# Conditioned weight layer, masked multi-head attention, output projection with residual

A Trainium2 kernel in raw Bass, and a series of changes to it. Each change is traced through the code, then its result is given.

The kernel writes one program per engine by hand: Python loops walk over ticks, each `At` table says what an engine issues at a tick, and counted semaphores order the engines. Attention runs over 64 cells of four batches each; the tensor engine makes Q, K, scores in `SC` and value products in `PV2`, from high and low float32r halves. Probabilities are transposed by the vector engine, moved block by block by SP DMAs into `PT`, `PT2` or `xr[1]`, and split into high and low halves before the value products. GpSimd adds `AC` to `AT`, SP stores `AT` to `at_d`, and the output projection then runs first for one group of four batches and after that for 14 pairs built from seven products each. Many tiles are allocated over the bytes of others, such as `LATE` over `KH` and `KL`, so waits alone separate the old use from the new.

## The inputs

The reference program's inputs, by name, type and shape:

~~~text
x: float32 [32, 128, 1024]
itok_B_1_198: int32 [32]
cond_1: float32 [32, 1]
L0_cond_weights: float32 [200, 128, 128]
L1_cond_Wq: float32 [1024, 1024]
L1_cond_Wk: float32 [1024, 1024]
L1_cond_Wv: float32 [1024, 1024]
L1_cond_Wo: float32 [1024, 1024]
~~~

## The kernel

This version passes the check below. Parts that the changes do not touch are left out, as marked.

~~~python
from contextlib import ExitStack
import numpy as np
import concourse.bass as bass
from concourse import mybir
B, S, D, H, HD = 32, 128, 1024, 16, 64
GB = 4
NG = B // GB
T = GB * S
DC = D // 128
NC = 4
NW = 200
NEG = -3.0e38
NGRP = 2 * NG
STEPS = 64
PAIR = 28
NP = B // 2
T_SEV = 64
T_ATT = T_SEV + PAIR * (NP - 2)
T_END = T_ATT + NGRP * STEPS
N_OUT = GB * 2
T_PAIR = T_END + N_OUT * DC
NPAIR = (NG - 1) * GB // 2
T_OUT = T_PAIR + NPAIR * PAIR
TICK = 4
T_START = -14
GROUP = (7, 0, 1, 2, 3, 4, 5, 6, 6, 7, 0, 1, 2, 3, 4, 5)
class At:
    def __init__(self):
        self.due = {}
    def put(self, t, item):
        self.due.setdefault(round(t * TICK), []).append(item)
    def __call__(self, tick):
        return self.due.get(tick, ())
def cond_attention(nc, x, idx, cond, w0, wq, wk, wv, wo, mask_d, ident_d, out):
    f32, f32r, i32 = mybir.dt.float32, mybir.dt.float32r, mybir.dt.int32
    ACT, ALU, AX = mybir.ActivationFunctionType, mybir.AluOpType, mybir.AxisListType.X
    pe, act, dve, pool, sp = nc.tensor, nc.scalar, nc.vector, nc.gpsimd, nc.sync
    x1_d = nc.dram_tensor("x1_scratch", [B, 128, D], f32).ap()
    xth_d = nc.dram_tensor("xth_scratch", [NG, 128, DC * T], f32).ap()
    xtl_d = nc.dram_tensor("xtl_scratch", [NG, 128, DC * T], f32).ap()
    v_d = nc.dram_tensor("v_scratch", [2, NG, 128, GB * 512], f32).ap()
    wh_d = nc.dram_tensor("wh_scratch", [4, 128, DC * 512], f32).ap()
    wl_d = nc.dram_tensor("wl_scratch", [4, 128, DC * 512], f32).ap()
    at_d = nc.dram_tensor("at_scratch", [NG, 128, DC * T], f32).ap()
    woh_d = nc.dram_tensor("woh_scratch", [8, 128, 4 * 512], f32).ap()
    wol_d = nc.dram_tensor("wol_scratch", [8, 128, 4 * 512], f32).ap()
    with ExitStack() as ctx:
        def sb(name, shape, dt=f32, where=ctx):
            return where.enter_context(nc.sbuf_tensor("t_" + name, shape, dt))
        def pb(name):
            return ctx.enter_context(nc.psum_tensor("p_" + name, [128, 512], f32))
        def sem(name):
            return ctx.enter_context(nc.semaphore(name))
# ... lines 54 to 59 left out
        XH = [sb("XH0", [128, DC, T], f32r)]
        XL = [sb("XL0", [128, DC, T], f32r)]
        WSH, WSL = [None] * 7, [None] * 7
        def slot(n, where):
            WSH[n] = sb(f"WSH{n}", [128, 4, 512], f32r, where)
            WSL[n] = sb(f"WSL{n}", [128, 4, 512], f32r, where)
        with ExitStack() as early:
            for n in range(3):
                slot(n, early)
            with nc.sbuf_tensor("t_W0a", [128, DC, 512], f32) as tile:
                W0 = [tile]
            slot(3, early)
        WH, WL = [], []
# ... lines 73 to 75 left out
        with ExitStack() as early:
            slot(4, early)
            with nc.sbuf_tensor("t_W0b", [128, DC, 512], f32) as tile:
# ... lines 79 to 84 left out
        with nc.sbuf_tensor("t_Y1", [128, DC, 256], f32) as tile:
            Y1 = tile
        with nc.sbuf_tensor("t_VV0", [128, GB, 8, 128], f32r) as tile:
            VV = [tile]
        VH = [sb("VH0", [128, GB, 512], f32r)]
        with nc.sbuf_tensor("t_R1", [128, 2, D], f32) as tile:
            R1 = tile
        VL = [sb("VL0", [128, GB, 512], f32r)]
        with ExitStack() as early:
            SH = sb("SH", [128, 4, 512], f32r, early)
            SL = sb("SL", [128, 4, 512], f32r, early)
        with ExitStack() as early:
            BH = sb("BH", [128, 4, 512], f32r, early)
            BL = sb("BL", [128, 4, 512], f32r, early)
        with nc.sbuf_tensor("t_VV1", [128, GB, 8, 128], f32r) as tile:
# ... lines 100 to 102 left out
        with ExitStack() as early:
            XR = sb("XR", [128, DC, 256], f32, early)
            with nc.sbuf_tensor("t_TS1", [128, 4, 512], f32) as tile:
                TS = [None, tile]
            GA = sb("GA", [128, 3, 512], f32, early)
            SUM = sb("SUM", [128, 3, 512], f32, early)
            VR = sb("VR", [128, 4, 512], f32, early)
            with nc.sbuf_tensor("t_TS0", [128, 4, 512], f32) as tile:
                TS[0] = tile
            PR = [sb(f"PR{n}", [128, 512], f32, early) for n in range(2)]
            PRH = sb("PRH", [128, 512], f32r, early)
            PRL = sb("PRL", [128, 512], f32r, early)
            XT = [sb(f"XT{n}", [128, D], f32, early) for n in range(3)]
# ... lines 116 to 120 left out
        with nc.sbuf_tensor("t_VX", [128, GB, 512], f32) as tile:
            VX = tile
        WEH = sb("WEH", [128, 4, 512], f32r)
        with nc.sbuf_tensor("t_TB", [128, 4, 8, 32], f32) as tile:
            TB = tile
            with nc.sbuf_tensor("t_PT2", [128, GB, 256], f32) as tile:
                PT2 = tile
        WEL = sb("WEL", [128, 4, 512], f32r)
        PT = sb("PT", [128, GB, 256])
        xr = [sb(f"xr{n}", [128, D]) for n in range(2)]
        PP = sb("PP", [128, GB, 2, 128])
        with nc.sbuf_tensor("t_LATE", [128, 4, 512], f32) as tile:
            LATE = tile
        KH = sb("KH", [128, GB, 256], f32r)
        KL = sb("KL", [128, GB, 256], f32r)
        QH = sb("QH", [128, T], f32r)
        QL = sb("QL", [128, T], f32r)
        with nc.sbuf_tensor("t_PS", [128, 8, 2, 128], f32r) as tile:
            PS = tile
        PTH = sb("PTH", [128, GB, 256], f32r)
        PTL = sb("PTL", [128, GB, 256], f32r)
        AT = sb("AT", [128, 2, 2, 128])
        AC = sb("AC", [128, 2, 2, 128])
        with nc.sbuf_tensor("t_WR", [128, 2, 512], f32) as tile:
            WR = tile
        OH = sb("OH", [128, 512], f32r)
        OL = sb("OL", [128, 512], f32r)
        PJ = [pb(f"PJ{n}") for n in range(3)]
        SC = [pb("SC0"), pb("SC1")]
        PV2 = ctx.enter_context(nc.psum_tensor("p_PV", [128, 2, 512], f32))
        PV = [PV2[:, 0, :], PV2[:, 1, :]]
        LP = pb("LP")
# ... lines 153 to 206 left out
        def block(kind, item):
            bank_of[kind, item] = len(order) % 3
            before[kind, item] = order[-3] if len(order) >= 3 else None
            order.append((kind, item))
# ... lines 211 to 293 left out
        for p in range(2):
            X_store.put((27, 48)[p], p)
        def quiet(cell):
            return T_ATT + 16 * cell + 21 + 9.5
        p_load, p_split, W_load = At(), At(), At()
# ... lines 299 to 302 left out
        for m in range(16, 32):
            p_load.put(quiet(1) - 22 + 11 * (m - 16) if m < 18 else quiet(m - 16) + 2.5, m)
            p_split.put(quiet(m - 14), m)
        for t, item in ((-19.75, (0, 0)), (-11.75, (1, 0)), (-10.5, (0, 1)), (-4, (1, 1)), (3, (0, 2)), (10, (1, 2))):
            W_load.put(T_ATT + t, item)
        for j in range(NGRP):
            t0 = T_ATT + STEPS * j
            for c in range(NC):
                n = 4 * j + c
                for i, kind in enumerate("qk"):
                    block(kind, n)
                    for d in range(DC):
                        step_at.put(t0 + 16 * c + 8 * i + d, (kind, n, d))
                done = t0 + 16 * c + 8
                late = 2.5 if n else 0
                q_ev.put(done + late, n)
# ... lines 319 to 325 left out
                    sc_at.put(a + k, GB * n + u)
                    mask_at.put(a + 1 + 2 * k, GB * n + u)
                    exp_at.put(a + (2, 3, 4, 5)[u], GB * n + u)
                move_at.put(a + 10, n)
                for k in range(2):
                    P = 2 * n + k
                    recip_at.put(a + 4 + 2 * k, P)
                    norm_at.put(a + 4.25 + 2 * k, P)
                    turn_at.put(a + 7.5 + 1.5 * k, P)
                    last = n == 4 * NGRP - 1
                    half_at.put(a + (20 if last else 25.25) + 0.5 * k, P)
                    ptl_at.put(a + (20.75 if last else 26) + 1.5 * k, P)
                    v = a + (25.25 + 3.25 * k if last else 29 + 4.5 * k)
                    own = v + (1.75 if n >= 4 * NGRP - 2 else (1.75, 8.5)[k])
                    for z in range(2):
                        pv_at.put(v, 2 * P + z)
                    other_at.put(v + 0.75, P)
                    own_at.put(own, P)
                    at_at.put(own + 1.25, P)
            if j and j != NG:
                for i in range(8):
                    X_load.put(t0 - STEPS + (12 + 5 * i if j == 1 else 24 + 4 * i if j == NG + 1 else (1, 6, 17, 22, 33, 38, 49, 54)[i]), (j, i))
            for k in range(2):
                V_load.put(t0 + (-11, 2.75)[k] if j == 0 else t0 - STEPS + (28 if j == 1 else 10), (j, k))
            for u in range(GB):
                v_split.put(t0 + (17, 19, 27.75, 28.75)[u] if j == 0 else t0 - STEPS + 51.75 + u + 14 * (u // 2), (j, u))
        t = T_ATT + STEPS * (NG - 1)
        for d, item in ((57, (2, 1)), (57.25, (2, 2)), (64.5, (3, 1)), (70, (3, 2)), (100, (2, 0)), (104, (3, 0))):
            W_load.put(t + d, item)
        W1_load = At()
        W1_load.put(t + 3, 0)
        for b in range(GB):
            t = T_END - STEPS + 4 + 16 * b
            y_load.put(t, b)
            y_high.put(t + 10, b)
            y_low.put(t + 11.5, b)
        turns = [(b, half) for half in (1, 0) for b in range(GB)]
        x1_load = At()
        for o in range(N_OUT):
            x1_load.put(T_END + 4 * o if o < 4 else T_END + 8 * o - 20, o)
        O_PLACE = (0, 1, 2, 3, 0, 1, 3, 2)
        O_load, O_add, O_split, O_fetch = At(), At(), At(), At()
        def O_cell(m):
            return quiet(19 + 5 * m // 4)
        for c in range(4):
            for place, k in ((0, 6), (1, 5), (3, 7), (2, 7)):
                O_load.put(O_cell(8 * (c - 1) + k) + 2 if c else quiet(17) + 3, (c, place))
            for k in range(8):
                O_split.put(O_cell(8 * c + k), (c, k))
                if k >= 4:
                    O_add.put(O_cell(8 * c + k) - 6, (c, k))
        for k, t in ((1, T_END - 22), (3, T_END - 34), (0, T_END - 7), (2, T_END + 2),
                     (6, T_END + 11), (5, T_END + 19), (4, T_END + 31), (7, T_END + 43)):
            O_fetch.put(t, (k, 0))
            O_fetch.put(t + 3, (k, 1))
        yp_load, xp_load, S_add, A_high, A_low, R_at, f_at, c_at, x_at, o_store = (At() for _ in range(10))
        for q in range(NPAIR):
            t = T_PAIR + PAIR * q
            early = t - PAIR
            yp_load.put(T_END + (24, 34)[q] if q < 2 else t - PAIR - 8, q)
            xp_load.put(t + 5 if q == 0 else t - PAIR + 8, q)
            for i in range(4):
                S_add.put(early + (1, 3, 7, 12)[i], (q, i))
            for i in range(7):
                A_high.put(early + (1, 2, 3, 5.5, 6.5, 10, 15)[i], (q, i))
                A_low.put(early + (2, 3, 4, 6.5, 7.5, 11, 16.5)[i], (q, i))
                R_at.put(t + 4 * i, (q, i))
# ... lines 393 to 401 left out
        def four(tile):
            return tile.rearrange("p (k s) -> p k s", k=4)
        def x_slot(bb):
            return 3 if bb == 3 else bb % 3
        def x_tile(bb):
            if bb == 3:
                return XR[:, 0:4, :].rearrange("p d s -> p (d s)")
            return XT[x_slot(bb)][:]
        def x_uses(bb):
            return sum(x_slot(k) == x_slot(bb) for k in range(bb + 1))
        def x_prior(bb):
            return max((k for k in range(bb) if x_slot(k) == x_slot(bb)), default=None)
        def x1_stores(z):
            return sum(x_slot(k) == z for k in range(B))
        XHP, XLP = ([t[:].rearrange("p d t -> p (d t)").rearrange("p (b d t) -> p b d t", b=2, d=DC) for t in ts] for ts in (XH, XL))
        def x_place(tile, bb, chunks):
            return tile[0][:, bb % GB // 2, chunks, bb % 2 * 128:bb % 2 * 128 + 128]
        def x_chunk(tile, z, d):
            return tile[z][:, :, d, :]
        opening_banks = [LP, PV[1], SC[1], PV[0], SC[0]]
        def l0_bank(bb, h):
            return opening_banks[(2 * bb + h) % 5] if bb < GB else (LP, PV[1])[h]
        def l0_bank_before(bb, h):
            i = 2 * bb + h
            if bb < GB:
                return i - 4 if i >= 5 else 0
            return 2 * GB if bb == GB else i - 1
        def wv_load(wi):
            return wi if wi < DC else DC + (wi - DC) // 2
        def wv_tile(wi):
            half, d = divmod(wi, DC)
            k, d = divmod(d, 4)
            high, low = ((WSH[(0, 2)[k]], WSL[(0, 2)[k]]) if half == 0 else (BH, BL) if k == 0 else (WSH[6], WSL[6]))
            return high[:, d, :], low[:, d, :]
        def raw_wv(c):
            return [TS[c % 2][:, n, :] for n in range(4)]
        T_PLACE = (0, 1, 3, 2)
        T_SLOT = (4, 3, 1, 5)
        def raw_x(p, b, k):
            return XR[:, 4 * k:4 * k + 4, b * 128:(b + 1) * 128]
        def x_sum(i):
            return (four(SUM[:, 0, :]), four(SUM[:, 1, :]), raw_x(0, 1, 0), four(SUM[:, 2, :]))[i]
        S_ORDER = (1, 2, 0, 3)
        def v_operand(p, i):
            if i in (0, 2, 5):
                k, b = {0: (0, 0), 2: (1, 0), 5: (1, 1)}[i]
                return tuple(x_place(t, 2 * p + b, slice(4 * k, 4 * k + 4)) for t in (XHP, XLP))
            s = S_ORDER[{1: 0, 3: 1, 4: 2, 6: 3}[i]]
            return four(SH[:, s, :]), four(SL[:, s, :])
        def v_bank(p, i):
            which = (0, 1, 0, 1, 2, 1, 2)[i]
            return (SC[0], SC[1], PV[0])[which] if p % 2 else PJ[which]
        def v_piece(n):
            if n < 2 * GB:
                return n % GB, n // GB
            p, i = divmod(n - 2 * GB, 4)
            b, half = ((0, 0), (1, 1), (1, 0), (0, 1))[i]
            return 2 * (p + 2) + b, half
        def v_slot(n):
            return VR[:, n % 4, :]
        def x_at_(j):
            return j % 2 if j < NG else (j + 1) % 2
        OPERAND = (0, 4, 1, 5, 3, 2, 6)
        def batches(q):
            b0 = GB * GROUP[NG + 1 + q // 2] + 2 * (q % 2)
            return b0, b0 + 1
        def operand(q, i):
            if q % 2:
                halves = XH[1][:, i, :], XL[1][:, i, :]
            elif i < 4:
                halves = VH[1][:, i, :], VL[1][:, i, :]
            elif i < 6:
                halves = tuple(t[:, 2 * (i - 4):2 * (i - 4) + 2, :].rearrange("p u s -> p (u s)") for t in (PTH, PTL))
            else:
                halves = QH[:], QL[:]
            return tuple(four(h) for h in halves)
        def turned(n):
            return TB[:] if n < 58 else WR[:].rearrange("p a (b c) -> p (a b) c", b=2).rearrange("p j (u q) -> p j u q", u=8)
        def p_tile(n):
            return PT if n % 2 == 0 else PT2 if n < 58 else xr[1][:].rearrange("p (i q) -> p i q", i=4)
        def v_high(tile, u):
            return tile[:, u].rearrange("p (a b) (c e) -> p a (b c) e", b=2, c=2)[:, :, 0:4:3, :]
        def v_low(tile, u):
            return tile[:, u].rearrange("p (a b) (c e) -> p a (b c) e", b=2, c=2)[:, :, 1:3, :]
        def by_heads(rows):
            return rows.rearrange("p (a b e) -> p a b e", a=4, b=2)
        def p_half(P, low):
            u = 4 * (P % 2)
            return PS[:, u:u + 4, low, :].rearrange("p u (i q) -> p u i q", i=4)
        def p_raw(P):
            u = 4 * (P % 2)
            return p_tile(P // 2)[:].rearrange("p i (u q) -> p u i q", u=8)[:, u:u + 4]
        def w_sum(i):
            return wo_tile((0, 6, 2, 5, 4, 7, 3)[i])
        def p_bank(q, i):
            which = (0, 1, 0, 1, 2, 1, 2)[i]
            return PJ[which] if q % 2 else (LP, SC[0], SC[1])[which]
        def y_half(q, k):
            if q % 2:
                return Y1[:, 4 * k:4 * k + 4, :].rearrange("p d (b s) -> p d b s", b=2)
            return (PP[:].rearrange("p u h k -> p (u h k)"), PT[:].rearrange("p u k -> p (u k)"))[k].rearrange("p (d b s) -> p d b s", d=4, b=2)
        def sums(i):
            return (WR[:, 0, :], WR[:, 1, :], None, AT[:].rearrange("p k u s -> p (k u s)"))[i].rearrange("p (d s) -> p d s", d=4)
        def raw_operand(q, i):
            if i < 3:
                b, k = ((0, 0), (0, 1), (1, 1))[i]
                return y_half(q, k)[:, :, b, :]
            if i == 5:
                return y_half(q, 0)[:, :, 1, :]
            return sums(i - 3)
        def x1_half(q, b, half):
            tile = R1[:, b, :] if q % 2 else xr[b][:]
            return tile[:, half * 512:(half + 1) * 512]
        def out_tile(o):
            return LATE[:, o % 4, :] if o % 4 >= 2 else xr[0][:, 512 * (o % 2):512 * (o % 2) + 512]
        def wo_rows(place):
            return xr[place // 2][:, 512 * (place % 2):512 * (place % 2) + 512]
        def wo_tile(k):
            tiles, half = {0: ((WH[0], WL[0]), 0), 1: ((VH[0], VL[0]), 0), 2: ((WH[0], WL[0]), 1), 3: ((WEH, WEL), 0),
                           4: ((WH[1], WL[1]), 0), 5: ((XH[0], XL[0]), 0), 6: ((WH[1], WL[1]), 1), 7: ((XH[0], XL[0]), 1)}[k]
            return tuple(t[:, 4 * half:4 * half + 4, :] for t in tiles)
        def qk_piece(m):
            if m < 16:
                return PR[m % 2][:], PRH[:], PRL[:]
            return xr[m % 2][:, 0:512], OH[:], OL[:]
        def y_piece(y):
            return xr[0][:].rearrange("p (d s) -> p d s", d=DC)
        def loads_of(j):
            return sum(x_at_(k) == x_at_(j) for k in range(1, j + 1) if k != NG)
        def pe_wait_bank(kind, item):
            old = before[kind, item]
            if old is None:
                return
            kind, i = old
# ... lines 536 to 541 left out
            else:
                pe.wait_ge(dve_out, i + 1)
        def three(bank, lh, ll, rh, rl, first, last, goes_on=False):
            pe.matmul(bank, lh, rh, start=first, stop=False, skip_group_check=goes_on)
            pe.matmul(bank, lh, rl, start=False, stop=False, skip_group_check=goes_on)
            return pe.matmul(bank, ll, rh, start=False, stop=last, skip_group_check=goes_on)
        def pe_plain_v(n, d):
            half, b = divmod(n, GB)
            if d == 0:
                pe_wait_bank("v", n)
            if b == 0:
                pe.wait_ge(dve_w, 8 * half + d + 1)
            if half == 0 and d % 4 == 0:
                pe.wait_ge(dve_X, 2 * b + d // 4 + 1)
            wh_, wl_ = wv_tile(8 * half + d)
            mm = three(PJ[bank_of["v", n]][:], x_place(XHP, b, d), x_place(XLP, b, d), wh_, wl_, d == 0, d == DC - 1)
            if d == DC - 1:
                mm.then_inc(pe_v, 1)
        def pe_step(kind, item, d):
            if kind == "v":
                pe_plain_v(item, d)
                return
            j, c = divmod(item, NC)
            n = 0 if kind == "q" else 1
            if d == 0:
# ... lines 567 to 612 left out
        def pe_v_step(p, i, d):
            if d == 0:
                pe_v_wait(p, i)
            lh, ll = v_operand(p, i)
            mm = three(v_bank(p, i)[:], lh[:, d], ll[:, d], WSH[i][:, d, :], WSL[i][:, d, :], i in (0, 1, 4) and d == 0, d == 3, i in (2, 3, 5, 6))
            if d == 3:
                mm.then_inc(pe_P, 1)
        def pe_scores(U):
            n, u = divmod(U, GB)
            cols = slice(u * 128, (u + 1) * 128)
            if u == 0:
                pe.wait_ge(dve_k, 2 * n + 2)
            if U == 0:
                pe.wait_ge(act_v, 2 * GB + NP - 2)
                pe.wait_ge(dve_g, 5 * (NP - 2))
            z = u // 2
            three(SC[z][:, 256 * (u % 2):256 * (u % 2) + 256], QH[:, cols], QL[:, cols], KH[:, u, :], KL[:, u, :], True, True).then_inc(pe_sc, 1)
        def pe_values(U):
            n, u, z = U // GB, U % GB, U % 2
            j, c = divmod(n, NC)
            P = U // 2
            if z == 0:
                pe.wait_ge(pool_pt, P + 1)
                if c == 0:
                    pe.wait_ge(pool_vl, GB * j + u + 2)
# ... lines 638 to 658 left out
        def pe_l0_b(bb, h):
            bank = l0_bank(bb, h)
            pe.wait_ge(act_x1, 2 * bb + h + 1)
            if bb == 0 and h == 0:
                pe.wait_ge(l_ident, 16)
            for k in range(4):
                tt = h * 4 + k
                mm = pe.transpose(bank[:, k * 128:(k + 1) * 128], x_tile(bb)[:, tt * 128:(tt + 1) * 128], ident[:])
            mm.then_inc(pe_b, 1)
# ... lines 668 to 702 left out
        def pe_zeros(n):
            pe.wait_ge(pool_z, 1)
            for _ in range(n):
                pe.matmul(PJ[2][:], PRL[:, 0:128], PRL[:], start=True, stop=True)
# ... lines 707 to 728 left out
        def act_x_halves(bb, h):
            act.wait_ge(l_x[x_slot(bb)], 16 * x_uses(bb))
            if bb:
                act.wait_ge(pe_a, 2 * bb + h - 1)
            act.activation(xh[h][:], x_tile(bb)[:, h * 512:(h + 1) * 512], ACT.Copy).then_inc(act_xh, 1)
# ... lines 734 to 753 left out
        def act_sum_high(p, i):
            k, s = p - 2, S_ORDER[i]
            act.wait_ge(pool_Z, 4 * k + s + 1)
            if k == 0:
                act.wait_ge(pe_v, 8)
            else:
                act.wait_ge(pe_P, 7 * (k - 1) + (1, 3, 4, 6)[i] + 1)
            act.activation(four(SH[:, s, :]), x_sum(s), ACT.Copy).then_inc(act_S, 1)
        def act_v_out(n):
            if n < 2 * GB:
                bank = PJ[bank_of["v", n]]
                act.wait_ge(pe_v, n + 1)
            else:
                k = (n - 2 * GB) // 4
                bank = v_bank(k + 2, 0)
                act.wait_ge(pe_P, 7 * k + 3)
            if n >= 4:
                act.wait_ge(s_V[n % 4], 16 * (n // 4))
            act.activation(v_slot(n), bank[:], ACT.Copy).then_inc(act_v, 1)
        def act_program():
            for tick in range(T_START * TICK, (T_OUT + 4) * TICK):
# ... lines 775 to 812 left out
                for m in p_split(tick):
                    raw, high, low = qk_piece(m)
                    act.wait_ge(l_p[m % 2], 16 * (m // 2 + 1))
                    if m:
                        act.wait_ge(s_p, 32 * m)
                    act.activation(high, raw, ACT.Copy).then_inc(act_p, 1)
                for n in kh_ev(tick):
                    act.wait_ge(pe_k, n + 1)
                    if n:
                        act.wait_ge(pe_sc, 4 * n)
                    else:
                        act.wait_ge(pool_z, 3)
                    pj = PJ[bank_of["k", n]][:].rearrange("p (b s) -> p b s", b=GB)
                    for h in range(2):
                        r = slice(64 * h, 64 * h + 64)
                        act.activation(KH[r, :, 128 * h:128 * h + 128], pj[r], ACT.Copy).then_inc(act_k, 1)
                for n in q_ev(tick):
                    act.wait_ge(pe_q, n + 1)
                    if n:
                        act.wait_ge(pe_sc, 4 * n)
                    else:
                        for z in range(3):
# ... lines 835 to 848 left out
                for P in other_at(tick):
                    k = P % 2
                    act.wait_ge(pe_pv, 2 * P + 2)
                    if P >= 2:
                        act.wait_ge(pool_at, P - 1)
                    act.activation(AC[0:64, k], PV2[64:128, :, 0:128], ACT.Copy).then_inc(act_c, 1)
                    act.activation(AC[64:128, k], PV2[0:64, :, 256:384], ACT.Copy).then_inc(act_c, 1)
                for y in y_high(tick):
                    act.wait_ge(l_y, 16 * (y + 1))
                    act.wait_ge(pe_k, 4 * (NGRP - 1))
                    act.activation(XH[1][:, :, y * 128:(y + 1) * 128], y_piece(y), ACT.Copy).then_inc(act_Y, 1)
                for c, k in O_split(tick):
# ... lines 861 to 882 left out
                for q in f_at(tick):
# ... lines 884 to 887 left out
                    else:
                        act.wait_ge(pe_sc, GB * 64)
                    act.activation(LATE[:, 0, :], p_bank(q, 0)[:], ACT.Copy).then_inc(act_f, 1)
        def dve_turn(P):
            n, k = divmod(P, 2)
            dve.wait_ge(pool_n, P + 1)
            if n == 0:
                dve.wait_ge(dve_g, 5 * (NP - 2))
            elif n == 58:
                dve.wait_ge(s_O, 32 * 32)
            elif k == 0:
                dve.wait_ge(l_P, 160 * n)
            pp = PP[:, 2 * k:2 * k + 2].rearrange("p u h (j c) -> p j (u h) c", j=4)
            dve.transpose(turned(n)[:, :, 4 * k:4 * k + 4, :], pp).then_inc(dve_t, 1)
# ... lines 902 to 935 left out
        def dve_program():
# ... lines 937 to 942 left out
            for tick in range(T_START * TICK, (T_OUT + 4) * TICK):
# ... lines 944 to 959 left out
                for wi in w_low(tick):
                    high, low = wv_tile(wi)
                    dve.wait_ge(act_w, wi + 1)
                    dve.tensor_tensor(low, W0[wi // 8][:, wi % 8, :], high.bitcast(f32), ALU.subtract).then_inc(dve_w, 1)
                for c, i in T_add(tick):
                    left, right = ((1, 0), (3, 1), (3, 0), (2, 3))[i]
# ... lines 966 to 971 left out
                for c, i in T_low(tick):
                    dve.wait_ge(act_T, 4 * c + i + 1)
                    high, low = WSH[T_SLOT[i]][:, c, :], WSL[T_SLOT[i]][:, c, :]
                    dve.tensor_tensor(low, raw_wv(c)[T_PLACE[i]], high.bitcast(f32), ALU.subtract).then_inc(dve_TL, 1)
                for m in p_split(tick - TICK):
                    raw, high, low = qk_piece(m)
                    dve.wait_ge(act_p, m + 1)
                    dve.tensor_tensor(low, raw, high.bitcast(f32), ALU.subtract).then_inc(dve_p, 1)
                for n in kl_ev(tick):
                    pj = PJ[bank_of["k", n]][:].rearrange("p (b s) -> p b s", b=GB)
# ... lines 982 to 988 left out
                for U in mask_at(tick):
                    n, u = divmod(U, GB)
                    bb = GROUP[n // NC] * GB + u
                    if n and u == 0:
                        dve.wait_ge(dve_t, 2 * n)
                    dve.wait_ge(pe_sc, GB * n + 2 * (u // 2) + 2)
                    if U == 0:
                        dve.wait_ge(l_mask, 16)
# ... lines 997 to 1010 left out
                for P in own_at(tick):
# ... lines 1012 to 1015 left out
                    for h in range(2):
                        r = slice(64 * h, 64 * h + 64)
                        both = PV2[r, :, 256 * h:256 * h + 256].rearrange("p u (a q) -> p u q a", a=2)
                        dve.tensor_reduce(AT[r, k], both, AX, ALU.add).then_inc(dve_M, 1)
                for y in y_low(tick):
                    cols = slice(y * 128, (y + 1) * 128)
# ... lines 1022 to 1030 left out
                    dve.wait_ge(act_A, 7 * q + i + 1)
                    ah, al = operand(q, i)
                    dve.tensor_tensor(al, raw_operand(q, i), ah.bitcast(f32), ALU.subtract).then_inc(dve_A, 1)
                for q, i in c_at(tick):
                    dve.wait_ge(pe_R, 7 * q + i + 2)
                    bank = p_bank(q, i + 1)[:]
                    if i == 0:
                        dve.wait_ge(act_f, q + 1)
                        if q:
                            dve.wait_ge(pool_x, 3 * q)
                        dve.tensor_tensor(LATE[:, 1, :], bank, LATE[:, 0, :], ALU.add).then_inc(dve_c, 1)
                    elif i == 2:
                        if q == 0:
                            dve.wait_ge(s_out[2], 32)
                        dve.tensor_tensor(LATE[:, 2, :], bank, LATE[:, 0, :], ALU.add).then_inc(dve_c, 1)
                    else:
                        b, half = {1: (0, 0), 3: (1, 1), 4: (1, 0), 5: (0, 1)}[i]
                        if i == 1:
                            dve.wait_ge(l_xp[q % 2], 32 * (q // 2 + 1))
                        else:
                            dve.wait_ge(pool_x, 3 * q + {3: 3, 4: 1, 5: 2}[i])
                        dve.tensor_tensor(x1_half(q, b, half), bank, x1_half(q, b, half), ALU.add).then_inc(dve_c, 1)
                if T_END * TICK <= tick < T_PAIR * TICK and tick % (DC * TICK) == DC * TICK - 1:
                    o = (tick - T_END * TICK) // (DC * TICK)
                    dve.wait_ge(pe_o, o + 1)
                    dve.wait_ge(l_x1[o % 4], 16 * (o // 4 + 1))
# ... lines 1057 to 1078 left out
        def pool_program():
            pool.memset(PRL[:].bitcast(f32), 0.0).then_inc(pool_z, 1)
            for tick in range(T_START * TICK, (T_OUT + 4) * TICK):
                if tick == (T_ATT - 20) * TICK:
                    pool.wait_ge(pe_b, 64)
                    pool.wait_ge(s_p, 32 * 16)
                    for z in range(3):
                        pool.wait_ge(s_x1[z], 16 * x1_stores(z))
                    pool.memset(KH[:].bitcast(f32), 0.0).then_inc(pool_z, 1)
                    pool.memset(KL[:].bitcast(f32), 0.0).then_inc(pool_z, 1)
                if tick == (T_ATT - 8) * TICK:
                    pool.wait_ge(dve_S, 4 * (NP - 2))
                    pool.memset(PT[:], 0.0).then_inc(pool_z, 1)
                    pool.wait_ge(dve_g, 5 * (NP - 2))
                    pool.memset(PT2[:], 0.0).then_inc(pool_z, 1)
                if tick == (T_END - 76) * TICK:
                    pool.wait_ge(dve_O, 32)
                    pool.memset(xr[1][:], 0.0).then_inc(pool_z, 1)
                for bb in l0_wi(tick):
                    pool.wait_ge(l_w0[bb % 4], 16 * (bb // 4 + 1))
# ... lines 1099 to 1120 left out
                for P in ptl_at(tick):
                    pool.wait_ge(act_pt, P + 1)
                    pool.tensor_tensor(p_half(P, 1), p_raw(P), p_half(P, 0).bitcast(f32), ALU.subtract).then_inc(pool_pt, 1)
                for P in at_at(tick):
                    pool.wait_ge(dve_M, 2 * P + 2)
                    pool.tensor_tensor(AT[:, P % 2], AT[:, P % 2], AC[:, P % 2], ALU.add).then_inc(pool_at, 1)
                for c, k in O_add(tick):
                    left, right = ((1, 0), (3, 1), (3, 0), (2, 3))[k - 4]
# ... lines 1129 to 1151 left out
                for q, i in x_at(tick):
# ... lines 1153 to 1156 left out
                    else:
                        pool.wait_ge(dve_c, 6 * q + (1, 3)[i - 1])
                    pool.tensor_tensor(x1_half(q, b, half), x1_half(q, b, half), LATE[:, i, :], ALU.add).then_inc(pool_x, 1)
        def sp_load_x(bb):
            old = x_prior(bb)
            if old is not None:
                sp.wait_ge(pe_b, 2 * old + 2)
                sp.wait_ge(s_x1[x_slot(bb)], 16 * (x_uses(bb) - 1))
            sp.dma_start(x_tile(bb), x[bb]).then_inc(l_x[x_slot(bb)], 16)
        def sp_load_w0(bb):
            z = bb % 4
            if bb == 0:
                sp.wait_ge(dve_ix, 3)
            if bb >= 4:
                sp.wait_ge(pool_wl, bb - 3)
            r = sp.value_load(ix2[0:1, bb:bb + 1], min_val=0, max_val=NW - 1)
            sp.dma_start(wr[z][:], w0[bass.ds(r, 1), :, :].rearrange("o c d -> (o c) d")).then_inc(l_w0[z], 16)
        def sp_load_wv(wi):
            half, d = divmod(wi, DC)
            sp.dma_start(W0[half][:, d, :], wv[d * 128:(d + 1) * 128, half * 512:(half + 1) * 512]).then_inc(l_wv[wv_load(wi)], 16)
        def sp_load_sums(c):
            if c >= 2:
                sp.wait_ge(dve_TL, 4 * (c - 1))
            for place in range(4):
                r0, c0 = 512 * (place // 2) + 128 * c, 512 * (place % 2)
                sp.dma_start(raw_wv(c)[place], wv[r0:r0 + 128, c0:c0 + 512]).then_inc(l_T[c % 2], 16)
        def sp_store_X(p):
            g, b = divmod(p, 2)
            sp.wait_ge(dve_X, 4 * p + 4)
            for tile, to in ((XHP, xth_d), (XLP, xtl_d)):
                src = tile[0][:, b].bitcast(f32).rearrange("p d t -> p (d t)")
                sp.dma_start(to[g][:, 2048 * b:2048 * b + 2048], src).then_inc(s_xt[b], 16)
        def sp_store_v(n):
            bb, half = v_piece(n)
            g, b = divmod(bb, GB)
            k, i = divmod(n - 2 * GB, 4)
            if n < 2 * GB:
                sp.wait_ge(act_v, n + 1)
            elif i == 0:
                sp.wait_ge(act_v, 2 * GB + k + 1)
            else:
                sp.wait_ge(dve_g, 5 * k + i + 2)
            sp.dma_start(v_d[half][g][:, b * 512:(b + 1) * 512], v_slot(n)).then_inc(s_V[n % 4], 16)
        def sp_load_qk(m):
            half, which = divmod(m // 8, 2)
            d = m % 8
            if m == 0:
                sp.wait_ge(dve_TL, 16)
            elif m == 16:
                for n in range(4):
                    sp.wait_ge(s_V[n], 16 * 16)
            elif m not in (1, 17):
                sp.wait_ge(dve_p, m - 1)
            sp.dma_start(qk_piece(m)[0], (wq, wk)[which][d * 128:(d + 1) * 128, half * 512:(half + 1) * 512]).then_inc(l_p[m % 2], 16)
        def sp_store_qk(m):
            cols = slice(m % 8 * 512, m % 8 * 512 + 512)
            raw, high, low = qk_piece(m)
            sp.wait_ge(act_p, m + 1)
            sp.dma_start(wh_d[m // 8][:, cols], high.bitcast(f32)).then_inc(s_p, 16)
            sp.wait_ge(dve_p, m + 1)
            sp.dma_start(wl_d[m // 8][:, cols], low.bitcast(f32)).then_inc(s_p, 16)
        def qk_half(n, low, cols):
            return (wh_d, wl_d)[low][n].rearrange("p (d e) -> p d e", d=DC)[:, :, cols]
# ... lines 1220 to 1232 left out
        def sp_load_W1():
            sp.wait_ge(s_p, 32 * 32)
            sp.wait_ge(pe_k, 4 * (NG - 1))
            for n in range(2):
                for low in range(2):
                    to = (XH[0], XL[0])[low][:, :, 128 * n:128 * n + 128].bitcast(f32)
                    sp.dma_start(to, qk_half(2 + n, low, slice(0, 128))).then_inc(l_W1, 16)
# ... lines 1240 to 1252 left out
        def sp_load_V(j, k):
            if j == 0:
                sp.wait_ge(dve_S, 4 * (NP - 2))
                for n in range(4):
                    sp.wait_ge(s_V[n], 16 * (15 + k))
            else:
                sp.wait_ge(pool_vl, GB * j)
            cols = slice(1024 * k, 1024 * k + 1024)
            sp.dma_start(VX[:, 2 * k:2 * k + 2, :].rearrange("p u e -> p (u e)"), v_d[j // NG][GROUP[j]][:, cols]).then_inc(l_V[k], 16)
        def sp_load_x1(o):
            b, half = turns[o]
            if o < 4:
                sp.wait_ge(dve_Y, GB)
                for z in range(3):
                    sp.wait_ge(s_x1[z], 16 * x1_stores(z))
                if o >= 2:
                    sp.wait_ge(pe_sc, GB * 64)
            else:
                sp.wait_ge(s_out[o % 4], 16)
            sp.dma_start(out_tile(o), x1_d[GROUP[NG] * GB + b][:, half * 512:(half + 1) * 512]).then_inc(l_x1[o % 4], 16)
        def sp_wait_at(rounds):
            for k in range(2):
                sp.wait_ge(s_at[k], 16 * NC * rounds)
        def sp_move_p(n):
            sp.wait_ge(dve_t, 2 * n + 2)
            if n == 0:
                sp.wait_ge(pool_z, 5)
            elif n >= 2:
                sp.wait_ge(pool_pt, 2 * n - 2)
            if n == 59:
                sp.wait_ge(pool_z, 6)
            for i in range(4):
                for j in range(i + 1):
                    src = turned(n)[32 * i:32 * i + 32, j].rearrange("a u q -> a (u q)")
                    sp.dma_start(p_tile(n)[32 * j:32 * j + 32, i, :], src).then_inc(l_P, 16)
        def sp_load_y(y):
            if y == 0:
                sp.wait_ge(dve_O, 32)
                sp_wait_at(NG + 1)
            else:
                sp.wait_ge(dve_Y, y)
            src = at_d[GROUP[NG]].rearrange("p (d t) -> p d t", d=DC)[:, :, y * 128:(y + 1) * 128]
            sp.dma_start(y_piece(y), src).then_inc(l_y, 16)
        def sp_load_wo_rows(c, place):
            if c == 0 and place == 0:
                sp.wait_ge(dve_p, 32)
            elif c:
                sp.wait_ge(dve_O, 8 * (c - 1) + (5, 6, 8, 7)[place])
                if place in (0, 3):
                    sp.wait_ge(pool_T, 4 * (c - 1) + (3 if place == 0 else 4))
            r0, c0 = 512 * (place // 2) + 128 * c, 512 * (place % 2)
            sp.dma_start(wo_rows(place), wo[r0:r0 + 128, c0:c0 + 512]).then_inc(l_rows[place], 16)
        def sp_store_wo(c, k):
            m, cols = 8 * c + k, slice(c * 512, (c + 1) * 512)
            sp.wait_ge(act_O, m + 1)
            sp.dma_start(woh_d[k][:, cols], OH[:].bitcast(f32)).then_inc(s_O, 16)
            sp.wait_ge(dve_O, m + 1)
            sp.dma_start(wol_d[k][:, cols], OL[:].bitcast(f32)).then_inc(s_O, 16)
        def sp_load_wo(k, low):
            if k == 3 and not low:
                sp.wait_ge(s_O, 32 * 32)
                sp.wait_ge(pool_vl, GB * NGRP)
            if k == 1:
                sp.wait_ge(pe_pv, 16 * (NGRP - 1))
            elif k in (0, 2):
                sp.wait_ge(pe_q, 64)
            elif k != 3:
                sp.wait_ge(pe_k, 64)
            sp.dma_start(wo_tile(k)[low].bitcast(f32).rearrange("p d e -> p (d e)"), (woh_d, wol_d)[low][k]).then_inc(l_O[k], 16)
        def sp_load_pair(q):
            g, b = divmod(batches(q)[0], GB)
            if q == 0:
                sp.wait_ge(pool_pt, 2 * 64)
            elif q == 1:
                sp.wait_ge(pe_o, GB)
# ... lines 1328 to 1335 left out
        def sp_load_pair_x1(q):
            if q == 0:
                for n in range(4):
                    sp.wait_ge(s_out[n], 16 * 2)
            elif q == 1:
                sp.wait_ge(pe_o, GB)
            else:
                sp.wait_ge(s_op[q % 2], 64 * (q // 2))
            for k, bb in enumerate(batches(q)):
                tile = R1[:, k, :] if q % 2 else xr[k][:]
                sp.dma_start(tile, x1_d[bb]).then_inc(l_xp[q % 2], 16)
        def sp_program():
# ... lines 1348 to 1365 left out
            for tick in range(T_START * TICK, (T_OUT + 4) * TICK):
# ... lines 1367 to 1397 left out
                for P in at_at(tick):
# ... lines 1399 to 1401 left out
                    sp.wait_ge(pool_at, P + 1)
                    sp.dma_start(at_d[GROUP[j]][:, t0:t0 + 256], AT[:, k].rearrange("p u s -> p (u s)")).then_inc(s_at[k], 16)
                for y in y_load(tick):
                    sp_load_y(y)
# ... lines 1406 to 1421 left out
                if T_END * TICK <= tick < T_PAIR * TICK and tick % (DC * TICK) == DC * TICK - 1:
                    o = (tick - T_END * TICK) // (DC * TICK)
                    b, half = turns[o]
                    sp.wait_ge(dve_out, o + 1)
                    sp.dma_start(out[GROUP[NG] * GB + b][:, half * 512:(half + 1) * 512], out_tile(o)).then_inc(s_out[o % 4], 16)
            for n in range(4):
                sp.wait_ge(s_out[n], 16 * 2)
            sp.wait_ge(s_op[0], 64 * 7)
            sp.wait_ge(s_op[1], 64 * 7)
            sp_wait_at(NGRP)
        sp_program()
        pool_program()
# ... lines 1434 to 1436 left out
_OUT = ((B, S, D), "float32")
def kernel(x, itok_B_1_198, cond_1, L0_cond_weights, L1_cond_Wq, L1_cond_Wk, L1_cond_Wv, L1_cond_Wo):
# ... lines 1439 to 1455 left out
    args = [nc.dram_tensor(n, a.shape, mybir.dt.from_np(a.dtype), kind="ExternalInput").ap() for n, a in arrays.items()]
    out = nc.dram_tensor("out", _OUT[0], mybir.dt.from_np(np.dtype(_OUT[1])), kind="ExternalOutput").ap()
# ... lines 1458 to 1461 left out
~~~

## The check

Each version is built for the chip and then run in the instruction-level simulator with its race detector on. The run must end, and the outputs must be finite and agree with the reference within bounds. A version can fail by a data race (a PSUM bank conflict among them), a semaphore race, a deadlock, NaN or inf, wrong values, a read of memory that it has not written, or a refusal by the build. The simulator fills memory that was never written with NaN and refuses most reads of bytes that still belong to an earlier tile.

## Change 1, to the kernel above

~~~diff
--- before.py
+++ after.py
@@ -459,6 +459,11 @@
             return 2 * (p + 2) + b, half
         def v_slot(n):
             return VR[:, n % 4, :]
+        def w_columns(tile):
+            return tile[:].rearrange("p d e -> p (d e)").rearrange("p (c d e) -> p c d e", c=NC, d=DC)
+        def first_columns(tile, n):
+            flat = tile[0][:].rearrange("p d t -> p (d t)")
+            return flat[:, 1024 * n:1024 * n + 1024].rearrange("p (d e) -> p d e", d=DC)
         def x_at_(j):
             return j % 2 if j < NG else (j + 1) % 2
         OPERAND = (0, 4, 1, 5, 3, 2, 6)
@@ -491,6 +496,10 @@
         def p_raw(P):
             u = 4 * (P % 2)
             return p_tile(P // 2)[:].rearrange("p i (u q) -> p u i q", u=8)[:, u:u + 4]
+        def at_tile(P):
+            if P < 2 * (4 * NGRP - 1):
+                return AT[:, P % 2]
+            return LATE[:, P % 2, 0:256].rearrange("p (u q) -> p u q", u=2)
         def w_sum(i):
             return wo_tile((0, 6, 2, 5, 4, 7, 3)[i])
         def p_bank(q, i):
@@ -501,7 +510,7 @@
                 return Y1[:, 4 * k:4 * k + 4, :].rearrange("p d (b s) -> p d b s", b=2)
             return (PP[:].rearrange("p u h k -> p (u h k)"), PT[:].rearrange("p u k -> p (u k)"))[k].rearrange("p (d b s) -> p d b s", d=4, b=2)
         def sums(i):
-            return (WR[:, 0, :], WR[:, 1, :], None, AT[:].rearrange("p k u s -> p (k u s)"))[i].rearrange("p (d s) -> p d s", d=4)
+            return (WR[:, 0, :], WR[:, 1, :], None, AC[:].rearrange("p k u s -> p (k u s)"))[i].rearrange("p (d s) -> p d s", d=4)
         def raw_operand(q, i):
             if i < 3:
                 b, k = ((0, 0), (0, 1), (1, 1))[i]
@@ -520,6 +529,8 @@
             tiles, half = {0: ((WH[0], WL[0]), 0), 1: ((VH[0], VL[0]), 0), 2: ((WH[0], WL[0]), 1), 3: ((WEH, WEL), 0),
                            4: ((WH[1], WL[1]), 0), 5: ((XH[0], XL[0]), 0), 6: ((WH[1], WL[1]), 1), 7: ((XH[0], XL[0]), 1)}[k]
             return tuple(t[:, 4 * half:4 * half + 4, :] for t in tiles)
+        def wo_half(k, low):
+            return wo_tile(k)[low].bitcast(f32).rearrange("p d e -> p (d e)")
         def qk_piece(m):
             if m < 16:
                 return PR[m % 2][:], PRH[:], PRL[:]
~~~

The change adds the helpers `w_columns`, `first_columns`, `at_tile` and `wo_half`, and makes entry 3 of `sums` a view of `AC` instead of `AT`. Two things are to be checked: whether the last `other_at` writes and `at_at` reads of `AC` are finished before a pair's sum is written there, and whether the four added helpers leave every issued instruction as it was.

`AC[:, k]` is written by the scalar engine at `other_at` and read by GpSimd at `at_at`, in the add into `AT[:, P % 2]` that increments `pool_at`. The last two, P = 126 and 127, bring `pool_at` to 127 and 128. SP stores `AT[:, k]` only after `sp.wait_ge(pool_at, P + 1)`. In the kernel above, which passes, the first pair's sum overwrites both halves of `AT`, so its waits already place it behind those two stores, and therefore behind `pool_at` 128. The diff changes no wait. The same sum, now written to `AC`, follows both reads of `AC` and the scalar writes that they consume. `AC` has the shape of `AT`, [128, 2, 2, 128], so the view keeps its 512 columns, and `raw_operand` reads the sum through the same `sums(3)`.

The four helpers appear in the diff only as `def` lines, and a `def` issues nothing. The add and the store still name `AT`, and `sp_load_wo` still names `wo_tile(k)[low]`. Only the tile behind `sums(3)` differs.

Verdict: it passes the check.

Result: the version passed the check.

## Change 2, to the kernel above

This one passes the check and is taken as given; a later change starts from it.

~~~diff
--- before.py
+++ after.py
@@ -346,9 +346,9 @@
                 for i in range(8):
                     X_load.put(t0 - STEPS + (12 + 5 * i if j == 1 else 24 + 4 * i if j == NG + 1 else (1, 6, 17, 22, 33, 38, 49, 54)[i]), (j, i))
             for k in range(2):
-                V_load.put(t0 + (-11, 2.75)[k] if j == 0 else t0 - STEPS + (28 if j == 1 else 10), (j, k))
+                V_load.put(t0 + (-11, 2.75)[k] if j == 0 else t0 - STEPS + (28 if j == 1 else 0.25), (j, k))
             for u in range(GB):
-                v_split.put(t0 + (17, 19, 27.75, 28.75)[u] if j == 0 else t0 - STEPS + 51.75 + u + 14 * (u // 2), (j, u))
+                v_split.put(t0 + (17, 19, 27.75, 28.75)[u] if j == 0 else t0 - STEPS + 46.5 + u + 14 * (u // 2), (j, u))
         t = T_ATT + STEPS * (NG - 1)
         for d, item in ((57, (2, 1)), (57.25, (2, 2)), (64.5, (3, 1)), (70, (3, 2)), (100, (2, 0)), (104, (3, 0))):
             W_load.put(t + d, item)
@@ -1265,8 +1265,6 @@
                 sp.wait_ge(dve_Y, GB)
                 for z in range(3):
                     sp.wait_ge(s_x1[z], 16 * x1_stores(z))
-                if o >= 2:
-                    sp.wait_ge(pe_sc, GB * 64)
             else:
                 sp.wait_ge(s_out[o % 4], 16)
             sp.dma_start(out_tile(o), x1_d[GROUP[NG] * GB + b][:, half * 512:(half + 1) * 512]).then_inc(l_x1[o % 4], 16)
~~~

## Change 3, on top of change 2

~~~diff
--- before.py
+++ after.py
@@ -335,7 +335,7 @@
                     last = n == 4 * NGRP - 1
                     half_at.put(a + (20 if last else 25.25) + 0.5 * k, P)
                     ptl_at.put(a + (20.75 if last else 26) + 1.5 * k, P)
-                    v = a + (25.25 + 3.25 * k if last else 29 + 4.5 * k)
+                    v = a + (24 + 4 * k if last else 29 + 4.5 * k)
                     own = v + (1.75 if n >= 4 * NGRP - 2 else (1.75, 8.5)[k])
                     for z in range(2):
                         pv_at.put(v, 2 * P + z)
@@ -1040,8 +1040,6 @@
                             dve.wait_ge(pool_x, 3 * q)
                         dve.tensor_tensor(LATE[:, 1, :], bank, LATE[:, 0, :], ALU.add).then_inc(dve_c, 1)
                     elif i == 2:
-                        if q == 0:
-                            dve.wait_ge(s_out[2], 32)
                         dve.tensor_tensor(LATE[:, 2, :], bank, LATE[:, 0, :], ALU.add).then_inc(dve_c, 1)
                     else:
                         b, half = {1: (0, 0), 3: (1, 1), 4: (1, 0), 5: (0, 1)}[i]
~~~

The change reschedules the last cell's `pe_values` and drops the `s_out[2]` wait before the first pair's write of `LATE[:, 2]`. Two things are to be checked: whether another wait on the vector engine's path proves that the output stores from `LATE[:, 2]` have finished, and whether the last cell's value products still follow the `pool_pt` counts and the draining of `PV2` they need.

Outputs 2 and 6 are stored from `LATE[:, 2]`, and each store adds 16 to `s_out[2]`, so 32 means both have finished. `sp_load_pair_x1(0)` waits for `16 * 2` on all four `s_out` before it issues two loads, each adding 16 to `l_xp[0]`. The vector engine's `c_at` step (0, 1) waits for `l_xp[0]` at 32. Steps (0, 1) and (0, 2) wait for `pe_R` at 3 and 4, and GpSimd takes `LATE[:, 2]` at `dve_c` count 3, the increment of step (0, 2). The write of `LATE[:, 2]` thus stands behind a wait that already implies `s_out[2]` at 32.

For cell 63 the products P = 126 and 127 move from a + 25.25 and a + 28.5 to a + 24 and a + 28. `pe_values` keeps its `pool_pt` waits of 127 and 128, whose subtractions stand at a + 20.75 and a + 22.25. P = 126 is drained at a + 24.75 and a + 25.75, before a + 28. Cell 62, 16 steps ahead, drains its second product at a + 18.25 and a + 19.25. Each producer named here keeps an earlier tick than its waiter, so these waits close no circle.

Verdict: it passes the check.

Result: the version passed the check.

## Change 4, to the kernel above

This one passes the check and is taken as given; later changes start from it.

~~~diff
--- before.py
+++ after.py
@@ -335,7 +335,7 @@
                     last = n == 4 * NGRP - 1
                     half_at.put(a + (20 if last else 25.25) + 0.5 * k, P)
                     ptl_at.put(a + (20.75 if last else 26) + 1.5 * k, P)
-                    v = a + (25.25 + 3.25 * k if last else 29 + 4.5 * k)
+                    v = a + (24 + 4 * k if last else 29 + 4.5 * k)
                     own = v + (1.75 if n >= 4 * NGRP - 2 else (1.75, 8.5)[k])
                     for z in range(2):
                         pv_at.put(v, 2 * P + z)
@@ -346,9 +346,9 @@
                 for i in range(8):
                     X_load.put(t0 - STEPS + (12 + 5 * i if j == 1 else 24 + 4 * i if j == NG + 1 else (1, 6, 17, 22, 33, 38, 49, 54)[i]), (j, i))
             for k in range(2):
-                V_load.put(t0 + (-11, 2.75)[k] if j == 0 else t0 - STEPS + (28 if j == 1 else 10), (j, k))
+                V_load.put(t0 + (-11, 2.75)[k] if j == 0 else t0 - STEPS + (28 if j == 1 else 7), (j, k))
             for u in range(GB):
-                v_split.put(t0 + (17, 19, 27.75, 28.75)[u] if j == 0 else t0 - STEPS + 51.75 + u + 14 * (u // 2), (j, u))
+                v_split.put(t0 + (17, 19, 27.75, 28.75)[u] if j == 0 else t0 - STEPS + (51.75 if j == 1 else 35.75) + u + 14 * (u // 2), (j, u))
         t = T_ATT + STEPS * (NG - 1)
         for d, item in ((57, (2, 1)), (57.25, (2, 2)), (64.5, (3, 1)), (70, (3, 2)), (100, (2, 0)), (104, (3, 0))):
             W_load.put(t + d, item)
~~~

## Change 5, on top of change 4

~~~diff
--- before.py
+++ after.py
@@ -490,7 +490,7 @@
             return PS[:, u:u + 4, low, :].rearrange("p u (i q) -> p u i q", i=4)
         def p_raw(P):
             u = 4 * (P % 2)
-            return p_tile(P // 2)[:].rearrange("p i (u q) -> p u i q", u=8)[:, u:u + 4]
+            return PT[:].rearrange("p i (u q) -> p u i q", u=8)[:, u:u + 4]
         def w_sum(i):
             return wo_tile((0, 6, 2, 5, 4, 7, 3)[i])
         def p_bank(q, i):
@@ -513,7 +513,7 @@
             tile = R1[:, b, :] if q % 2 else xr[b][:]
             return tile[:, half * 512:(half + 1) * 512]
         def out_tile(o):
-            return LATE[:, o % 4, :] if o % 4 >= 2 else xr[0][:, 512 * (o % 2):512 * (o % 2) + 512]
+            return xr[o // 2 % 2][:, 512 * (o % 2):512 * (o % 2) + 512]
         def wo_rows(place):
             return xr[place // 2][:, 512 * (place % 2):512 * (place % 2) + 512]
         def wo_tile(k):
~~~

The change makes `p_raw` return a view of `PT` for every cell and makes `out_tile` use halves of `xr[0]` and `xr[1]`. Two things are to be checked: whether `p_raw` names the tile that `sp_move_p` filled for odd as well as even cells, and whether the `sp_load_x1` loads into `xr[1]` avoid its remaining uses as `p_tile`.

`p_tile` gives `PT` to even cells, `PT2` to odd cells below 58 and `xr[1]` to later odd ones, and `sp_move_p` still fills those tiles. For P = 2, the first half of cell 1, `p_raw(2)` now names `PT`, while the move of cell 1 filled `PT2`. GpSimd's subtraction for P = 2 is therefore a read of `PT`, and it makes the third increment of `pool_pt`. `sp_move_p(2)` writes `PT` after waiting for `dve_t` 6 and `pool_pt` at `2 * n - 2`, which is 2. Count 2 covers P = 0 and 1 only, and `dve_t` 6 counts the transposes through cell 2, not the subtraction of cell 1. The DMA may overwrite `PT` under that read: a data race. The low halves of odd cells are also taken from the wrong tile.

`out_tile(2)` is now in `xr[1]`, loaded at `T_END + 8` after `dve_Y`, `s_x1` and `pe_sc` 256. `sp_move_p(63)` also writes `xr[1]` and waits for `dve_t` 128 and `pool_pt` 124, never for `l_x1[2]`. This is a second race, but it lies at the last cell, and cell 2 is met first.

Verdict: it fails with a data race.

Result: the version failed with a data race.

~~~text
RaceCondition: Single-core race (core 0)
WRITE(t_PT) without proper synchronization with prior op READ(t_PT) which is Pool instruction #202, but this WRITE is only synchronized with Pool instructions through #201. The current op is SDMA packets on HWDGE queue of SP (qSPDynamicHW) engines 0,1,2,3,4,5,6,7,8,9,10,11,12,13,14,15 (#323 on engine 0).
Prior Instruction I-3255 :  PL TensorTensor wait:S[pt_high]>=3 out=[dt.float32r@t_PS_set+128:[[2048, 128], [256, 4], [1, 128]]] in=[dt.float32@t_PT_set:[[1024, 128], [32, 4], [256, 4], [1, 32]], dt.float32@t_PS_set:[[2048, 128], [256, 4], [1, 128]]] op=AluOpType.subtract  update:S[pt_low]++1
[cut]
~~~
